# A change to a kernel

A Trainium2 kernel in Tile for eight cores. Each change is traced through the code before it is run; then its result is given, and at the end why.

## The inputs

From the reference program:

~~~python
kernel_name = 'mk_conv_preact_d1_conv_nchw8_9882b9'
_drawn_inputs = setup_float32
def setup_float32(seed: int = 0):
    np.random.seed(seed)
    _w = jnp.asarray
    def _rec_inputs():
        import jax
        import jax.numpy as jnp
        _gk = jax.random.key(0)
        x = -0.000125 + 0.9999 * jax.random.normal(jax.random.fold_in(_gk, 1), (32, 8, 256, 512), jnp.float32)
        return x
    x = _rec_inputs()
    def _L0_conv_setup():
        import jax, jax.numpy as jnp
        import numpy as np
        T, B, N, D = (32, 8, 256, 512)
        TAU = 2.0
        VTH = 1.0
        ALPHA = 4.0
        def _spike(v):
            s = jax.nn.sigmoid(ALPHA * v)
            return s + jax.lax.stop_gradient((v > 0).astype(v.dtype) - s)
        key = jax.random.key(0)
        k0, k1, k2 = jax.random.split(key, 3)
        scale = 1.0 / np.sqrt(D)
        return {'x': jax.random.normal(k0, (T, B, N, D), jnp.float32), 'tr_mx': jnp.zeros((B, N, D), jnp.float32), 'W_lif': jax.random.normal(k1, (D, D), jnp.float32) * scale, 'b_lif': jnp.zeros((D,), jnp.float32), 'W_rec': jax.random.normal(k2, (D, D), jnp.float32) * scale, 'b_rec': jnp.zeros((D,), jnp.float32)}
    _L0_conv_all = _L0_conv_setup()
    _L0_conv_in = {k: v for k, v in _L0_conv_all.items() if k in ('tr_mx', 'W_lif', 'b_lif', 'W_rec', 'b_rec', )}
    del _L0_conv_all
    return {
        "x": x,
        "L0_conv_tr_mx": _L0_conv_in["tr_mx"],
        "L0_conv_W_lif": _L0_conv_in["W_lif"],
        "L0_conv_b_lif": _L0_conv_in["b_lif"],
        "L0_conv_W_rec": _L0_conv_in["W_rec"],
        "L0_conv_b_rec": _L0_conv_in["b_rec"],
    }
def setup_float32(seed=0):
    import zlib
    import numpy as np
    out = dict(_drawn_inputs(seed))
    spreads = {'L0_conv_tr_mx': (0.0, 0.587), 'L0_conv_b_lif': (0.0, 0.1), 'L0_conv_b_rec': (0.0, 0.1)}
    factors = {}
    for name, (base, spread) in spreads.items():
        noise = np.random.default_rng([zlib.crc32(name.encode()), seed]).standard_normal(out[name].shape)
        drawn = base * np.exp(spread * noise) if base else spread * noise
        out[name] = jnp.asarray(drawn.astype(out[name].dtype))
    for name, factor in factors.items():
        out[name] = (out[name] * factor).astype(out[name].dtype)
    return out
def setup_inputs():
    return {k: jnp.asarray(v).astype(jnp.bfloat16) for k, v in setup_float32(0).items()}
~~~

## The kernel

This version passes the check below.

~~~python
import ml_dtypes
import numpy as np
from concourse import bass, mybir
from concourse.libnrt import (
    PhysicalAddress,
    get_dma_mask_from_physical,
    logical_to_physical_core_id,
)
A = mybir.AluOpType
AF = mybir.ActivationFunctionType
ET = mybir.EngineType
BF = mybir.dt.bfloat16
F32 = mybir.dt.float32
T, B, N, D = 32, 8, 256, 512
NARM = 256
RING = 5
EARLY = 12
CHUNK = 2
BATCHES = [1, 1] + [2] * 15
LOCAL = 6
POW = 2
OUTSTANDING = 2
LEAD = 7
XT = 18
def input_shard_spec():
    return {
        "x": (None, ("core_a", "core_b"), None, None),
        "L0_conv_tr_mx": (("core_a", "core_b", "hbm"), None, None),
    }
def _consts():
    c = np.zeros((128, 40), np.float32)
    c[:, 0:32] = 2.0 ** np.arange(32)[None, :]
    c[:, 32] = 1.0
    c[65, 33] = -1.0
    return c
def _constb():
    c = np.zeros((128, 384), np.float32)
    c[:, 0:128] = np.eye(128)
    c[:, [128 + 64, 128 + 65, 128 + 96]] = -1.0
    c[:, [256 + 0, 256 + 32]] = 1.0
    return c.astype(ml_dtypes.bfloat16)
def _sel():
    s = np.zeros((8, 8, 128), np.float32)
    for r in range(8):
        s[r, 2 * (r // 2) : 2 * (r // 2) + 2, :] = 1.0 / (2 * N * D)
    return s.reshape(64, 128)
def kernel(tc, ins, outs):
    nc = tc.nc
    x, out = ins["x"], outs[0]
    consts = nc.inline_tensor(_consts(), name="gn_consts")
    constb = nc.inline_tensor(_constb(), name="gn_constb")
    seld = nc.inline_tensor(_sel(), name="gn_sel")
    batch_of, starts = {}, []
    t0 = 0
    for j, n in enumerate(BATCHES):
        starts.append(t0)
        for t in range(t0, t0 + n):
            batch_of[t] = j
        t0 += n
    with (
        tc.tile_pool(name="const", bufs=1) as cp,
        tc.tile_pool(name="work", bufs=2) as wp,
        tc.tile_pool(name="pst", bufs=1, space=bass.MemoryType.PSUM) as pst,
        tc.tile_pool(name="ps1", bufs=2, space=bass.MemoryType.PSUM) as ps1,
        tc.tile_pool(name="ps2", bufs=2, space=bass.MemoryType.PSUM) as ps2,
        tc.tile_pool(name="pss", bufs=1, space=bass.MemoryType.PSUM) as pss,
    ):
        ring = [cp.tile([128, 8, 2 * D], BF, name=f"ring{i}") for i in range(RING)]
        recvs = {j: cp.tile([8, 2 * n], F32, name=f"recv{j}") for j, n in enumerate(BATCHES) if starts[j] >= LOCAL}
        xs, xo = {}, {}
        cst = cp.tile([128, 40], F32, name="cst")
        onesn = cp.tile([128, 128], F32, name="onesn")
        half = cp.tile([128, 32], F32, name="half")
        cbf = cp.tile([128, 384], BF, name="cbf")
        sel = cp.tile([8, 128], F32, name="sel")
        wlh = [cp.tile([128, 2, D], BF, name=f"wl{k}") for k in range(2)]
        wl = [wlh[k // 2][:, k % 2, :] for k in range(4)]
        ones1 = cp.tile([128, 1], BF, name="ones1")
        both0 = cp.tile([128, 2, 2 * D], BF, name="both0")
        wr = cp.tile([128, 4, D], BF, name="wr")
        bl = cp.tile([1, D], BF, name="bl")
        br = cp.tile([128, 2, D], BF, name="br")
        lst = cp.tile([128, D], BF, name="lst")
        warm = cp.tile([128, 128], BF, name="warm")
        ident = cbf[:, 0:128]
        mem = cp.tile([128, 2 * D], BF, name="mem", tag="xx", bufs=XT)
        for t in range(T):
            if t < EARLY:
                xs[t] = cp.tile([128, 2 * D], BF, name=f"x{t}", tag="xx", bufs=XT)
            else:
                xs[t] = cp.tile([128, 2 * D], BF, name=f"x{t}")
        chunks = [list(range(t, min(T, t + CHUNK))) for t in range(EARLY, T, CHUNK)]
        def load_x(t):
            src = x[t, bass.ds(own, 1)].rearrange("o (p q) d -> p (o q d)", q=2)
            nc.sync.dma_start(out=xs[t][:], in_=src)
        def load_other(t):
            src = x[t, bass.ds(1 - own, 1)].rearrange("o (p q) d -> p (o q d)", q=2)
            xo[t] = wp.tile([128, 2 * D], BF, name=f"xo{t}", tag="xo", bufs=4)
            nc.sync.dma_start(out=xo[t][:], in_=src)
        with (
            tc.collective(
                replica_groups=[list(range(8))],
                shared_outs=[r[:] for r in ring] + [r[:] for r in recvs.values()] + [xs[t][:] for t in range(EARLY, T)],
                sems=len(recvs) + 2 * RING + 2 + len(chunks),
            ) as cc,
            tc.manual_schedule(),
        ):
            sems = list(cc.sems)
            st_sems = {j: sems.pop() for j in recvs}
            arr_sems = [sems.pop() for _ in range(RING)]
            credits = [sems.pop() for _ in range(RING)]
            fed = [sems.pop() for _ in chunks]
            told = sems.pop()
            arr_half = sems.pop()
            parts = {}
            negm, rstd, rs2, R = {}, {}, {}, {}
            def part(j, o=""):
                if (j, o) not in parts:
                    parts[j, o] = cp.tile([128, 2 * BATCHES[j]], F32, name=f"part{o}{j}")
                return parts[j, o]
            def add_up(t, src, o="", on_dve=False):
                j = batch_of[t]
                i = t - starts[j]
                p = part(j, o)[:, i : i + 1]
                if on_dve:
                    jd = wp.tile([128, 2 * D], BF, name="jd", bufs=1)
                    nc.vector.tensor_scalar(jd[:], src[:], 1.0, 0.0, op0=A.mult, op1=A.add, accum_out=p)
                else:
                    ja = wp.tile([128, 2 * D], BF, name="ja", bufs=1)
                    nc.scalar.activation(ja[:], src[:], AF.Identity, accum_out=p)
            summed = {}
            def sum_both(j):
                n = BATCHES[j]
                sums = pss.tile([128, n], F32, name="sums", tag="st")
                todo = [(i, src[starts[j] + i], c) for i in range(n) for src in (xs, xo) for c in range(8)]
                for k, (i, src, c) in enumerate(todo):
                    nc.tensor.matmul(
                        sums[:, i : i + 1],
                        src[:, c * 128 : (c + 1) * 128],
                        ones1[:],
                        start=(k == 0),
                        stop=(k == len(todo) - 1),
                    )
                summed[j] = sums
            def sum_keep(j):
                nc.vector.tensor_copy(part(j)[:, 0 : BATCHES[j]], summed.pop(j)[:])
            def square_up(t, src, o=""):
                j = batch_of[t]
                n, i = BATCHES[j], t - starts[j]
                ja = wp.tile([128, 2 * D], BF, name="ja", bufs=1)
                nc.scalar.activation(ja[:], src[:], AF.Square, accum_out=part(j, o)[:, n + i : n + i + 1])
            def stats_send(j):
                n = BATCHES[j]
                loc = pss.tile([1, 2 * n], F32, name="loc", tag="st")
                nc.tensor.matmul(loc[:], cst[:, 32:33], part(j)[:], start=True, stop=True)
                mine = cp.tile([1, 2 * n], F32, name=f"mine{j}")
                nc.scalar.copy(mine[:], loc[:])
                inc = cc.remote_dma_broadcast_einops(
                    recvs[j][:], mine[:], remote_sem=st_sems[j], repeat="R p f -> S (R p) f"
                )
                cc.wait_inc(st_sems[j], inc, acquire=[recvs[j][:]])
            def stats_finish(j):
                n, s0 = BATCHES[j], starts[j]
                tot = pss.tile([128, 2 * n], F32, name="tot", tag="st")
                if s0 < LOCAL:
                    nc.tensor.matmul(tot[:], onesn[:], part(j)[:], start=True, stop=False)
                    nc.tensor.matmul(tot[:], onesn[:], part(j, "o")[:], start=False, stop=True)
                else:
                    nc.tensor.matmul(tot[:], sel[:], recvs[j][:], start=True, stop=True)
                ms = cp.tile([128, 2 * n], F32, name=f"ms{j}")
                m, e2 = ms[:, 0:n], ms[:, n : 2 * n]
                nm = cp.tile([128, n], F32, name=f"nm{j}")
                ve = cp.tile([128, n], F32, name=f"ve{j}")
                rd = cp.tile([128, n], F32, name=f"rd{j}")
                r2 = cp.tile([128, n], F32, name=f"r2{j}")
                sd = cp.tile([128, n], F32, name=f"sd{j}")
                rr = cp.tile([128, n], BF, name=f"rr{j}")
                for i in range(n):
                    t = s0 + i
                    negm[t] = nm[:, i : i + 1]
                    rstd[t] = rd[:, i : i + 1]
                    rs2[t] = r2[:, i : i + 1]
                    R[t] = rr[:, i : i + 1]
                nc.vector.tensor_copy(ms[:], tot[:])
                yield
                nc.vector.scalar_tensor_tensor(ve[:], m, -1.0, m, op0=A.mult, op1=A.mult)
                nc.vector.tensor_scalar(nm[:], m, -1.0, None, op0=A.mult)
                yield
                nc.vector.tensor_tensor(ve[:], ve[:], e2, op=A.add)
                nc.vector.tensor_copy(rr[64:128, :], ms[64:128, 0:n])
                yield
                nc.vector.tensor_scalar(ve[:], ve[:], 0.0, 1e-5, op0=A.max, op1=A.add)
                nc.vector.tensor_tensor(rr[96:128, :], ms[96:128, 0:n], rr[96:128, :], op=A.subtract)
                if s0 < POW:
                    nc.gpsimd.tensor_tensor(rd[:], ve[:], half[:, 0:n], op=A.pow)
                    yield
                    nc.vector.tensor_tensor(rr[0:64, :], ve[0:64, :], rd[0:64, :], op=A.mult)
                    nc.vector.tensor_tensor(sd[:], ve[:], rd[:], op=A.mult)
                    nc.vector.tensor_tensor(r2[:], rd[:], cst[:, s0 : s0 + n], op=A.mult)
                else:
                    nc.scalar.activation(sd[:], ve[:], AF.Sqrt)
                    yield
                    nc.vector.tensor_copy(rr[0:64, :], sd[0:64, :])
                    nc.vector.reciprocal(rd[:], sd[:])
                    yield
                    nc.vector.tensor_tensor(r2[:], rd[:], cst[:, s0 : s0 + n], op=A.mult)
                nc.vector.tensor_tensor(rr[32:64, :], sd[32:64, :], rr[32:64, :], op=A.subtract)
            pending = []
            def small(k=1):
                for _ in range(k):
                    while pending:
                        try:
                            next(pending[0])
                            break
                        except StopIteration:
                            pending.pop(0)
            half_a, half_b = range(2), range(2, 4)
            xT, xm, p1, g = {}, {}, {}, {}
            state = {}
            def transposed(block):
                pt = pst.tile([128, 4, 256], BF, name="pt")
                for k in range(4):
                    for q in range(2):
                        a = q * D + k * 128
                        nc.tensor.transpose(pt[:, k, q * 128 : (q + 1) * 128], block(slice(a, a + 128)), ident)
                return pt
            def first(t):
                if t == 0:
                    pt = transposed(lambda c: both0[:, bass.ds(own_pe, 1), c].rearrange("p o f -> p (o f)"))
                else:
                    pt = transposed(lambda c: xs[t][:, c])
                xT[t] = cp.tile([128, 4, 256], BF, name=f"xT{t}", tag="xx", bufs=XT)
                i = t - starts[batch_of[t]]
                total = part(batch_of[t])[:, i : i + 1]
                if t == 0:
                    nc.vector.tensor_copy(xT[t][:], pt[:])
                elif t < LOCAL:
                    nc.scalar.activation(xT[t][:], pt[:], AF.Copy)
                else:
                    nc.scalar.activation(xT[t][:], pt[:], AF.Identity, accum_out=total)
            def center(t):
                xm[t] = wp.tile([128, 4, 256], BF, name="xm")
                if t == 0:
                    nc.gpsimd.tensor_scalar(xm[t][:], xT[t][:], negm[t], None, op0=A.add)
                    return
                nc.scalar.activation(xm[t][:], xT[t][:], AF.Identity, bias=negm[t])
            def shifted(t):
                src = xs[t][:]
                if t == 0:
                    src = both0[:, bass.ds(own_pool, 1), :].rearrange("p o f -> p (o f)")
                nc.gpsimd.tensor_tensor(xs[t][:], src, br[:].rearrange("p q d -> p (q d)"), op=A.add)
            def product_raw(t, part=range(4), ks=range(4)):
                if t not in p1:
                    p1[t] = ps1.tile([128, 4, 256], F32, name="p1")
                for e in part:
                    for k in ks:
                        nc.tensor.matmul(
                            p1[t][:, e, :],
                            wl[k][:, e * 128 : (e + 1) * 128],
                            xT[t][:, k, :],
                            start=(k == 0 and e % 2 == 0),
                            stop=False,
                        )
            def product_bias(t):
                for e in range(4):
                    nc.tensor.matmul(
                        p1[t][:, e, :],
                        lst[:, e * 128 : (e + 1) * 128],
                        R[t].broadcast_to([128, 256]),
                        start=False,
                        stop=(e % 2 == 1),
                    )
            def charge(t):
                Y = wp.tile([128, 4, 256], F32, name="Y", bufs=1)
                nc.vector.scalar_tensor_tensor(Y[:], p1[t][:], rs2[t], state["u"][:], op0=A.mult, op1=A.add)
                state["Y"] = Y
            def gate(t):
                g[t] = wp.tile([128, 4, 256], BF, name="g")
                nc.vector.scalar_tensor_tensor(
                    g[t][:], state["Y"][:], float(2.0 ** (t + 1)), xm[t][:], op0=A.is_le, op1=A.mult
                )
            def reset(t):
                u = wp.tile([128, 4, 256], F32, name="u", bufs=1)
                nc.vector.scalar_tensor_tensor(
                    u[:], state["Y"][:], float(2.0 ** (t + 1)), state["Y"][:], op0=A.is_le, op1=A.mult
                )
                state["u"] = u
            p2s = {}
            def second(t, halves=range(2)):
                for q in halves:
                    p2 = ps2.tile([128, D], F32, name="p2")
                    for k in range(4):
                        nc.tensor.matmul(
                            p2[:], g[t][:, k, q * 128 : (q + 1) * 128], wr[:, k, :], start=(k == 0), stop=(k == 3)
                        )
                    p2s[t, q] = p2
            def final(t, q):
                nc.vector.scalar_tensor_tensor(
                    ring[t % RING][:, 0, q * D : (q + 1) * D],
                    p2s.pop((t, q))[:],
                    rstd[t],
                    xs[t][:, q * D : (q + 1) * D],
                    op0=A.mult,
                    op1=A.add,
                )
            def phys(lg, r, par):
                return PhysicalAddress.from_phys(logical_to_physical_core_id(lg - lg % 8 + r, par, trn_type="TRN2"))
            def engines_for(me, peers):
                masks = {i: get_dma_mask_from_physical(me.phys, peers[i].phys) for i in range(1, 8)}
                engs = {}
                for i in sorted(masks, key=lambda i: bin(masks[i]).count("1")):
                    engs[i] = next(e for e in range(16) if masks[i] >> e & 1 and e not in engs.values())
                return engs
            feeds = {c + 4: c for c in range(len(chunks))}
            def ship(t, half=None):
                s, nxt = t % RING, (t + 1) % RING
                slot = ring[s][:] if half is None else ring[s][:, :, half * D : (half + 1) * D]
                arrived = arr_half if half == 0 else arr_sems[s]
                for arm in tc.SwitchCoreId([ET.Pool], n=NARM):
                    lg, par = arm.logical, arm.node_id_4 & 1
                    r = lg % 8
                    peers = [phys(lg, i, par) for i in range(8)]
                    c = feeds.get(t)
                    if c is not None and r == 1:
                        mask = get_dma_mask_from_physical(arm.pa.phys, peers[0].phys)
                        for i in chunks[c]:
                            cc.remote_dma(
                                xs[i][:],
                                xo[i][:],
                                remote_sem=fed[c],
                                pid=peers[0].pnc,
                                routing_id=peers[0].rid,
                                dma_engine_mask=mask,
                            )
                    if c is not None and r == 0:
                        mask = get_dma_mask_from_physical(peers[1].phys, arm.pa.phys)
                        cc.wait_inc(
                            fed[c], len(chunks[c]) * bin(mask).count("1"), acquire=[xs[i][:] for i in chunks[c]]
                        )
                    if r != 0:
                        mask = get_dma_mask_from_physical(arm.pa.phys, peers[0].phys)
                        if t >= RING:
                            cc.wait_inc(credits[s], 1, block_collective=True)
                        cc.remote_dma(
                            slot[:, r, :],
                            slot[:, 0, :],
                            remote_sem=arrived,
                            pid=peers[0].pnc,
                            routing_id=peers[0].rid,
                            dma_engine_mask=mask,
                        )
                    else:
                        if half == 0:
                            cc.wait_entry_barrier(synchronizes=[ring[s][:]])
                        if RING <= t + 1 < T:
                            engs = engines_for(arm.pa, peers)
                            cc.remote_sem_update(
                                credits[nxt],
                                pid=peers[1].pnc,
                                routing_id=peers[1].rid,
                                dma_engine_mask=1 << engs[1],
                                release=[ring[nxt][:]],
                                local_sem=told,
                            )
                            cc.remote_dma_fused(
                                [
                                    bass.RemoteDMATransfer(
                                        dma_engine_mask=1 << engs[i],
                                        srcs=[],
                                        dsts=[
                                            bass.Dst(None, rid=peers[i].rid, pnc=peers[i].pnc, write_sem=credits[nxt].sem)
                                        ],
                                        alu_op=bass.HOSTGEN_ALU_COPY,
                                    )
                                    for i in range(2, 8)
                                ],
                                local_sem=told,
                            )
                        if t == T - 1:
                            cc.wait_inc(told, 7 * (T - RING), block_collective=True)
                        tot = sum(bin(get_dma_mask_from_physical(p.phys, peers[0].phys)).count("1") for p in peers[1:])
                        cc.wait_inc(arrived, tot, acquire=[slot])
            pieces = []
            def store(t, half=None):
                slot = ring[t % RING][:]
                dst = out[t].rearrange("b (p q) d -> p b (q d)", q=2)
                with tc.If(pid == 0):
                    for i in range(2 if half is None else 1):
                        if half is None:
                            part = (slice(None), slice(4 * i, 4 * i + 4), slice(None))
                        else:
                            part = (slice(None), slice(None), slice(half * D, half * D + D))
                        if len(pieces) >= OUTSTANDING:
                            nc.sync.keepalive_nop([nc.sync.lower_ap(pieces[-OUTSTANDING])])
                        nc.sync.dma_start(out=dst[part], in_=slot[part])
                        pieces.append(dst[part])
            wld = ins["L0_conv_W_lif"][:, :].rearrange("(h k p) e -> h p k e", p=128, k=2)
            nc.scalar.dma_start(out=cbf[:], in_=constb[:, :])
            for i in range(2):
                nc.sync.dma_start(out=both0[:, i, :], in_=x[0, i].rearrange("(p q) d -> p (q d)", q=2))
            nc.scalar.dma_start(out=wlh[0][:], in_=wld[0])
            nc.sync.dma_start(out=wlh[1][:], in_=wld[1])
            nc.scalar.dma_start(out=mem[:], in_=ins["L0_conv_tr_mx"][0].rearrange("(p q) d -> p (q d)", q=2))
            nc.gpsimd.dma_start(out=cst[:], in_=consts[:, :])
            nc.gpsimd.dma_start(out=bl[:], in_=ins["L0_conv_b_lif"][:].rearrange("(o d) -> o d", o=1))
            pid = nc.sync.partition_id()
            own = pid % 2
            own_pe = nc.tensor.partition_id() % 2
            own_pool = nc.gpsimd.partition_id() % 2
            nc.vector.memset(warm[:], 0.0)
            nc.vector.memset(onesn[:], 1.0 / (2 * N * D))
            nc.vector.memset(half[:], -0.5)
            nc.vector.memset(ones1[:], 1.0)
            for j in range(1, len(BATCHES) - len(recvs)):
                nc.vector.memset(part(j, "o")[:, 0 : BATCHES[j]], 0.0)
            wact = cp.tile([128, 8], F32, name="wact")
            nc.vector.memset(wact[:], 0.0)
            nc.scalar.activation(wact[:], wact[:], AF.Sqrt)
            load_x(1)
            load_other(1)
            nc.sync.dma_start(out=wr[:], in_=ins["L0_conv_W_rec"][:, :].rearrange("(k p) e -> p k e", p=128))
            nc.sync.dma_start(
                out=br[:],
                in_=ins["L0_conv_b_rec"][:].rearrange("(o q d) -> o q d", o=1, q=1).broadcast_to([128, 2, D]),
            )
            load_x(2)
            load_other(2)
            load_x(3)
            load_other(3)
            nc.sync.dma_start(out=sel[:], in_=seld[bass.ds(pid * 8, 8), :])
            load_x(4)
            load_other(4)
            for t in range(5, EARLY):
                load_x(t)
            def busy(n):
                wps = ps2.tile([128, D], F32, name="p2")
                for _ in range(n):
                    nc.tensor.matmul(wps[:], warm[:], warm[:, 0:1].broadcast_to([128, D]), start=True, stop=True)
            busy(6)
            add_up(0, both0[:, 0, :], "", True)
            square_up(0, both0[:, 0, :])
            add_up(0, both0[:, 1, :], "o", True)
            first(0)
            square_up(0, both0[:, 1, :], "o")
            rows = ps2.tile([128, D], F32, name="p2")
            for k in range(4):
                nc.tensor.matmul(rows[:], cbf[:, 128:256], wl[k], start=(k == 0), stop=False)
            fin = stats_finish(0)
            for _ in range(4):
                next(fin)
            nc.tensor.matmul(rows[:], cbf[0:1, 256:384], bl[:], start=False, stop=True)
            rowh = wp.tile([128, D], BF, name="rowh", tag="jd", bufs=1)
            nc.scalar.copy(rowh[:], rows[:])
            nc.vector.scalar_tensor_tensor(lst[:], rowh[:], cst[:, 33:34], rows[:], op0=A.mult, op1=A.add)
            for _ in fin:
                pass
            center(0)
            product_raw(0, half_a)
            square_up(1, xs[1])
            memt = transposed(lambda c: mem[:, c])
            u0 = wp.tile([128, 4, 256], F32, name="u", bufs=1)
            nc.scalar.activation(u0[:], memt[:], AF.Copy)
            state["u"] = u0
            product_raw(0, half_b)
            product_bias(0)
            square_up(1, xo[1], "o")
            def paced(t):
                if t < 3 or t - 3 >= len(chunks):
                    return
                c = chunks[t - 3]
                nc.sync.keepalive_nop([nc.sync.lower_ap(xm[t][:])])
                with tc.If(pid != 0):
                    for i in c:
                        load_x(i)
                for i in c:
                    xo[i] = wp.tile([128, 2 * D], BF, name=f"xo{i}", tag="xo", bufs=4)
                with tc.If(pid == 1):
                    for i in c:
                        nc.sync.dma_start(out=xo[i][:], in_=x[i, 0].rearrange("(p q) d -> p (q d)", q=2))
            def ship_out(t, half=None):
                ship(t, half)
                store(t, half)
            def finish(t):
                pending.append(stats_finish(batch_of[t]))
                small()
            def square_own(*ts):
                for t in ts:
                    if t < T:
                        square_up(t, xs[t])
            def square_other(t):
                square_up(t, xo[t], "o")
            def take(*ts):
                for t in ts:
                    if t < T:
                        first(t)
            def tell(t):
                if t < T and t >= LOCAL and (t == T - 1 or batch_of[t + 1] != batch_of[t]):
                    stats_send(batch_of[t])
            charge(0)
            first(1)
            sum_both(1)
            sum_keep(1)
            gate(0)
            finish(1)
            shifted(0)
            product_raw(1, half_a)
            second(0, [0])
            small(3)
            square_up(2, xs[2])
            square_up(2, xo[2], "o")
            reset(0)
            center(1)
            small(9)
            final(0, 0)
            ship_out(0, 0)
            product_raw(1, half_b)
            product_bias(1)
            square_own(3)
            take(2)
            sum_both(2)
            sum_keep(2)
            second(0, [1])
            shifted(1)
            square_other(3)
            charge(1)
            gate(1)
            final(0, 1)
            ship_out(0, 1)
            take(3)
            product_raw(2, half_a)
            finish(2)
            small(3)
            product_raw(2, half_b)
            second(1, [0])
            shifted(2)
            square_own(4)
            center(2)
            reset(1)
            small(9)
            product_bias(2)
            second(1, [1])
            take(4)
            final(1, 0)
            square_other(4)
            load_other(5)
            charge(2)
            final(1, 1)
            ship_out(1)
            product_raw(3)
            product_bias(3)
            sum_both(3)
            shifted(3)
            square_own(5)
            gate(2)
            second(2)
            take(5)
            square_other(5)
            sum_keep(3)
            reset(2)
            center(3)
            final(2, 0)
            finish(4)
            shifted(4)
            take(6)
            square_own(6)
            charge(3)
            small(1)
            final(2, 1)
            ship_out(2)
            paced(3)
            product_raw(4)
            take(7)
            gate(3)
            small(2)
            square_own(7)
            center(4)
            second(3, [0])
            tell(7)
            reset(3)
            small(9)
            product_bias(4)
            second(3, [1])
            final(3, 0)
            shifted(5)
            take(8)
            square_own(8)
            charge(4)
            final(3, 1)
            ship_out(3)
            paced(4)
            product_raw(5)
            product_bias(5)
            take(9)
            square_own(9)
            gate(4)
            second(4)
            tell(9)
            center(5)
            reset(4)
            final(4, 0)
            shifted(6)
            take(10)
            square_own(10)
            charge(5)
            final(4, 1)
            ship_out(4)
            paced(5)
            finish(6)
            product_raw(6)
            take(11)
            small(2)
            gate(5)
            small()
            second(5)
            center(6)
            square_own(11)
            reset(5)
            take(12)
            square_own(12)
            tell(11)
            small(9)
            product_bias(6)
            final(5, 0)
            shifted(7)
            for t in range(6, T):
                if t + 2 < T and starts[batch_of[t + 2]] == t + 2:
                    pending.append(stats_finish(batch_of[t + 2]))
                    steps = (1, 1, 2)
                else:
                    steps = (1, 9, 0)
                charge(t)
                small(steps[0])
                final(t - 1, 1)
                small(steps[1])
                ship_out(t - 1)
                paced(t)
                if t + 1 < T:
                    product_raw(t + 1)
                    product_bias(t + 1)
                if t + 2 < T:
                    shifted(t + 2)
                take(t + LEAD)
                square_own(t + LEAD)
                gate(t)
                second(t)
                if t + 1 < T:
                    center(t + 1)
                tell(t + LEAD)
                small(steps[2])
                reset(t)
                final(t, 0)
            final(T - 1, 1)
            ship_out(T - 1)
~~~

## The check

Each version is built for the chip and then run in the instruction-level simulator with its race detector on. The run must end, and the outputs must be finite and agree with the reference within bounds. A version can fail by a data race, a semaphore race, a deadlock, NaN or inf, wrong values, a read of memory that it has not written, or a refusal by the build. The simulator fills memory that was never written with NaN and refuses most reads of bytes that still belong to an earlier tile. Tile gives a tile its slot at its first write; tiles of one tag take their slots in the order in which the code first writes them, while other ready work may be reordered; a deadlock over slots is found when the kernel is built.

## Change 1, to the kernel above

~~~diff
--- before.py
+++ after.py
@@ -17,11 +17,11 @@
 EARLY = 12
 CHUNK = 2
 BATCHES = [1, 1] + [2] * 15
-LOCAL = 6
+LOCAL = 8
 POW = 2
 OUTSTANDING = 2
-LEAD = 7
-XT = 18
+LEAD = 4
+XT = 16
 def input_shard_spec():
     return {
         "x": (None, ("core_a", "core_b"), None, None),
@@ -39,17 +39,17 @@
     c[:, [128 + 64, 128 + 65, 128 + 96]] = -1.0
     c[:, [256 + 0, 256 + 32]] = 1.0
     return c.astype(ml_dtypes.bfloat16)
-def _sel():
-    s = np.zeros((8, 8, 128), np.float32)
-    for r in range(8):
-        s[r, 2 * (r // 2) : 2 * (r // 2) + 2, :] = 1.0 / (2 * N * D)
-    return s.reshape(64, 128)
+def _pick():
+    s = np.zeros((8, 128, 2, 128), np.float32)
+    s[1:, :, 0] = 1.0 / (2 * N * D)
+    s[0, :, 1] = 1.0 / (2 * N * D)
+    return s.reshape(1024, 256)
 def kernel(tc, ins, outs):
     nc = tc.nc
     x, out = ins["x"], outs[0]
     consts = nc.inline_tensor(_consts(), name="gn_consts")
     constb = nc.inline_tensor(_constb(), name="gn_constb")
-    seld = nc.inline_tensor(_sel(), name="gn_sel")
+    pickd = nc.inline_tensor(_pick(), name="gn_pick")
     batch_of, starts = {}, []
     t0 = 0
     for j, n in enumerate(BATCHES):
@@ -66,20 +66,20 @@
         tc.tile_pool(name="pss", bufs=1, space=bass.MemoryType.PSUM) as pss,
     ):
         ring = [cp.tile([128, 8, 2 * D], BF, name=f"ring{i}") for i in range(RING)]
-        recvs = {j: cp.tile([8, 2 * n], F32, name=f"recv{j}") for j, n in enumerate(BATCHES) if starts[j] >= LOCAL}
+        msgs = {j: cp.tile([128, 2 * n], F32, name=f"msg{j}") for j, n in enumerate(BATCHES) if starts[j] >= LOCAL}
         xs, xo = {}, {}
         cst = cp.tile([128, 40], F32, name="cst")
         onesn = cp.tile([128, 128], F32, name="onesn")
         half = cp.tile([128, 32], F32, name="half")
         cbf = cp.tile([128, 384], BF, name="cbf")
-        sel = cp.tile([8, 128], F32, name="sel")
+        pick = cp.tile([128, 256], F32, name="pick")
         wlh = [cp.tile([128, 2, D], BF, name=f"wl{k}") for k in range(2)]
         wl = [wlh[k // 2][:, k % 2, :] for k in range(4)]
         ones1 = cp.tile([128, 1], BF, name="ones1")
         both0 = cp.tile([128, 2, 2 * D], BF, name="both0")
         wr = cp.tile([128, 4, D], BF, name="wr")
         bl = cp.tile([1, D], BF, name="bl")
-        br = cp.tile([128, 2, D], BF, name="br")
+        br = cp.tile([128, 1, D], BF, name="br")
         lst = cp.tile([128, D], BF, name="lst")
         warm = cp.tile([128, 128], BF, name="warm")
         ident = cbf[:, 0:128]
@@ -95,18 +95,18 @@
             nc.sync.dma_start(out=xs[t][:], in_=src)
         def load_other(t):
             src = x[t, bass.ds(1 - own, 1)].rearrange("o (p q) d -> p (o q d)", q=2)
-            xo[t] = wp.tile([128, 2 * D], BF, name=f"xo{t}", tag="xo", bufs=4)
+            xo[t] = wp.tile([128, 2 * D], BF, name=f"xo{t}", tag="xo", bufs=6)
             nc.sync.dma_start(out=xo[t][:], in_=src)
         with (
             tc.collective(
                 replica_groups=[list(range(8))],
-                shared_outs=[r[:] for r in ring] + [r[:] for r in recvs.values()] + [xs[t][:] for t in range(EARLY, T)],
-                sems=len(recvs) + 2 * RING + 2 + len(chunks),
+                shared_outs=[r[:] for r in ring] + [r[:] for r in msgs.values()] + [xs[t][:] for t in range(EARLY, T)],
+                sems=len(msgs) + 2 * RING + 2 + len(chunks),
             ) as cc,
             tc.manual_schedule(),
         ):
             sems = list(cc.sems)
-            st_sems = {j: sems.pop() for j in recvs}
+            st_sems = {j: sems.pop() for j in msgs}
             arr_sems = [sems.pop() for _ in range(RING)]
             credits = [sems.pop() for _ in range(RING)]
             fed = [sems.pop() for _ in chunks]
@@ -128,11 +128,12 @@
                 else:
                     ja = wp.tile([128, 2 * D], BF, name="ja", bufs=1)
                     nc.scalar.activation(ja[:], src[:], AF.Identity, accum_out=p)
-            summed = {}
-            def sum_both(j):
+            summed, comb = {}, {}
+            def sum_up(j):
                 n = BATCHES[j]
                 sums = pss.tile([128, n], F32, name="sums", tag="st")
-                todo = [(i, src[starts[j] + i], c) for i in range(n) for src in (xs, xo) for c in range(8)]
+                srcs = (xs, xo) if starts[j] < LOCAL else (xo,)
+                todo = [(i, src[starts[j] + i], c) for i in range(n) for src in srcs for c in range(8)]
                 for k, (i, src, c) in enumerate(todo):
                     nc.tensor.matmul(
                         sums[:, i : i + 1],
@@ -142,31 +143,30 @@
                         stop=(k == len(todo) - 1),
                     )
                 summed[j] = sums
-            def sum_keep(j):
-                nc.vector.tensor_copy(part(j)[:, 0 : BATCHES[j]], summed.pop(j)[:])
+            def combine(j):
+                n = BATCHES[j]
+                comb[j] = cp.tile([128, 2 * n], F32, name=f"comb{j}")
+                if starts[j] < LOCAL:
+                    nc.vector.tensor_copy(comb[j][:, 0:n], summed.pop(j)[:])
+                else:
+                    nc.vector.tensor_tensor(comb[j][:, 0:n], summed.pop(j)[:], part(j)[:, 0:n], op=A.add)
+                nc.vector.tensor_tensor(comb[j][:, n : 2 * n], part(j)[:, n : 2 * n], part(j, "o")[:, n : 2 * n], op=A.add)
             def square_up(t, src, o=""):
                 j = batch_of[t]
                 n, i = BATCHES[j], t - starts[j]
                 ja = wp.tile([128, 2 * D], BF, name="ja", bufs=1)
                 nc.scalar.activation(ja[:], src[:], AF.Square, accum_out=part(j, o)[:, n + i : n + i + 1])
-            def stats_send(j):
-                n = BATCHES[j]
-                loc = pss.tile([1, 2 * n], F32, name="loc", tag="st")
-                nc.tensor.matmul(loc[:], cst[:, 32:33], part(j)[:], start=True, stop=True)
-                mine = cp.tile([1, 2 * n], F32, name=f"mine{j}")
-                nc.scalar.copy(mine[:], loc[:])
-                inc = cc.remote_dma_broadcast_einops(
-                    recvs[j][:], mine[:], remote_sem=st_sems[j], repeat="R p f -> S (R p) f"
-                )
-                cc.wait_inc(st_sems[j], inc, acquire=[recvs[j][:]])
             def stats_finish(j):
                 n, s0 = BATCHES[j], starts[j]
                 tot = pss.tile([128, 2 * n], F32, name="tot", tag="st")
-                if s0 < LOCAL:
+                if s0 == 0:
                     nc.tensor.matmul(tot[:], onesn[:], part(j)[:], start=True, stop=False)
                     nc.tensor.matmul(tot[:], onesn[:], part(j, "o")[:], start=False, stop=True)
+                elif s0 < LOCAL:
+                    nc.tensor.matmul(tot[:], onesn[:], comb[j][:], start=True, stop=True)
                 else:
-                    nc.tensor.matmul(tot[:], sel[:], recvs[j][:], start=True, stop=True)
+                    nc.tensor.matmul(tot[:], pick[:, 0:128], comb[j][:], start=True, stop=False)
+                    nc.tensor.matmul(tot[:], pick[:, 128:256], msgs[j][:], start=False, stop=True)
                 ms = cp.tile([128, 2 * n], F32, name=f"ms{j}")
                 m, e2 = ms[:, 0:n], ms[:, n : 2 * n]
                 nm = cp.tile([128, n], F32, name=f"nm{j}")
@@ -245,10 +245,11 @@
                     return
                 nc.scalar.activation(xm[t][:], xT[t][:], AF.Identity, bias=negm[t])
             def shifted(t):
-                src = xs[t][:]
+                dst = xs[t][:].rearrange("p (q d) -> p q d", q=2)
+                src = dst
                 if t == 0:
-                    src = both0[:, bass.ds(own_pool, 1), :].rearrange("p o f -> p (o f)")
-                nc.gpsimd.tensor_tensor(xs[t][:], src, br[:].rearrange("p q d -> p (q d)"), op=A.add)
+                    src = both0[:, bass.ds(own_pool, 1), :].rearrange("p o (q d) -> p (o q) d", q=2)
+                nc.gpsimd.tensor_tensor(dst, src, br[:].broadcast_to([128, 2, D]), op=A.add)
             def product_raw(t, part=range(4), ks=range(4)):
                 if t not in p1:
                     p1[t] = ps1.tile([128, 4, 256], F32, name="p1")
@@ -311,7 +312,8 @@
                 for i in sorted(masks, key=lambda i: bin(masks[i]).count("1")):
                     engs[i] = next(e for e in range(16) if masks[i] >> e & 1 and e not in engs.values())
                 return engs
-            feeds = {c + 4: c for c in range(len(chunks))}
+            feeds = {2 * c + 6: c for c in range(len(chunks))}
+            news = {starts[j] - 3: j for j in msgs}
             def ship(t, half=None):
                 s, nxt = t % RING, (t + 1) % RING
                 slot = ring[s][:] if half is None else ring[s][:, :, half * D : (half + 1) * D]
@@ -321,6 +323,20 @@
                     r = lg % 8
                     peers = [phys(lg, i, par) for i in range(8)]
                     c = feeds.get(t)
+                    j = news.get(t)
+                    if j is not None and r == 1:
+                        mask = get_dma_mask_from_physical(arm.pa.phys, peers[0].phys)
+                        cc.remote_dma(
+                            msgs[j][:],
+                            comb[j][:],
+                            remote_sem=st_sems[j],
+                            pid=peers[0].pnc,
+                            routing_id=peers[0].rid,
+                            dma_engine_mask=mask,
+                        )
+                    if j is not None and r == 0:
+                        mask = get_dma_mask_from_physical(peers[1].phys, arm.pa.phys)
+                        cc.wait_inc(st_sems[j], bin(mask).count("1"), acquire=[msgs[j][:]])
                     if c is not None and r == 1:
                         mask = get_dma_mask_from_physical(arm.pa.phys, peers[0].phys)
                         for i in chunks[c]:
@@ -411,8 +427,8 @@
             nc.vector.memset(onesn[:], 1.0 / (2 * N * D))
             nc.vector.memset(half[:], -0.5)
             nc.vector.memset(ones1[:], 1.0)
-            for j in range(1, len(BATCHES) - len(recvs)):
-                nc.vector.memset(part(j, "o")[:, 0 : BATCHES[j]], 0.0)
+            for j in msgs:
+                nc.vector.memset(msgs[j][:], 0.0)
             wact = cp.tile([128, 8], F32, name="wact")
             nc.vector.memset(wact[:], 0.0)
             nc.scalar.activation(wact[:], wact[:], AF.Sqrt)
@@ -421,16 +437,17 @@
             nc.sync.dma_start(out=wr[:], in_=ins["L0_conv_W_rec"][:, :].rearrange("(k p) e -> p k e", p=128))
             nc.sync.dma_start(
                 out=br[:],
-                in_=ins["L0_conv_b_rec"][:].rearrange("(o q d) -> o q d", o=1, q=1).broadcast_to([128, 2, D]),
+                in_=ins["L0_conv_b_rec"][:].rearrange("(o q d) -> o q d", o=1, q=1).broadcast_to([128, 1, D]),
             )
             load_x(2)
             load_other(2)
             load_x(3)
             load_other(3)
-            nc.sync.dma_start(out=sel[:], in_=seld[bass.ds(pid * 8, 8), :])
-            load_x(4)
-            load_other(4)
-            for t in range(5, EARLY):
+            nc.sync.dma_start(out=pick[:], in_=pickd[bass.ds(pid * 128, 128), :])
+            for t in range(4, 7):
+                load_x(t)
+                load_other(t)
+            for t in range(7, EARLY):
                 load_x(t)
             def busy(n):
                 wps = ps2.tile([128, D], F32, name="p2")
@@ -464,19 +481,20 @@
             product_raw(0, half_b)
             product_bias(0)
             square_up(1, xo[1], "o")
+            def load_rest(*ts):
+                for t in ts:
+                    with tc.If(pid != 0):
+                        load_other(t)
             def paced(t):
-                if t < 3 or t - 3 >= len(chunks):
+                if t < 5 or t % 2 == 0 or (t - 5) // 2 >= len(chunks):
                     return
-                c = chunks[t - 3]
+                c = chunks[(t - 5) // 2]
                 nc.sync.keepalive_nop([nc.sync.lower_ap(xm[t][:])])
                 with tc.If(pid != 0):
                     for i in c:
                         load_x(i)
-                for i in c:
-                    xo[i] = wp.tile([128, 2 * D], BF, name=f"xo{i}", tag="xo", bufs=4)
-                with tc.If(pid == 1):
                     for i in c:
-                        nc.sync.dma_start(out=xo[i][:], in_=x[i, 0].rearrange("(p q) d -> p (q d)", q=2))
+                        load_other(i)
             def ship_out(t, half=None):
                 ship(t, half)
                 store(t, half)
@@ -493,13 +511,10 @@
                 for t in ts:
                     if t < T:
                         first(t)
-            def tell(t):
-                if t < T and t >= LOCAL and (t == T - 1 or batch_of[t + 1] != batch_of[t]):
-                    stats_send(batch_of[t])
+            first(1)
+            sum_up(1)
             charge(0)
-            first(1)
-            sum_both(1)
-            sum_keep(1)
+            combine(1)
             gate(0)
             finish(1)
             shifted(0)
@@ -517,121 +532,152 @@
             product_bias(1)
             square_own(3)
             take(2)
-            sum_both(2)
-            sum_keep(2)
             second(0, [1])
+            sum_up(2)
             shifted(1)
             square_other(3)
             charge(1)
             gate(1)
+            combine(2)
+            finish(2)
             final(0, 1)
             ship_out(0, 1)
             take(3)
-            product_raw(2, half_a)
-            finish(2)
+            product_raw(2)
             small(3)
-            product_raw(2, half_b)
-            second(1, [0])
+            second(1)
             shifted(2)
             square_own(4)
             center(2)
             reset(1)
             small(9)
             product_bias(2)
-            second(1, [1])
             take(4)
             final(1, 0)
             square_other(4)
-            load_other(5)
+            load_other(7)
             charge(2)
             final(1, 1)
             ship_out(1)
+            load_rest(8)
             product_raw(3)
             product_bias(3)
-            sum_both(3)
             shifted(3)
             square_own(5)
+            square_other(5)
             gate(2)
             second(2)
+            sum_up(3)
+            center(3)
+            reset(2)
+            final(2, 0)
+            combine(3)
             take(5)
-            square_other(5)
-            sum_keep(3)
-            reset(2)
-            center(3)
-            final(2, 0)
+            shifted(4)
+            charge(3)
             finish(4)
-            shifted(4)
-            take(6)
-            square_own(6)
-            charge(3)
-            small(1)
             final(2, 1)
             ship_out(2)
-            paced(3)
+            load_rest(9)
+            small()
+            gate(3)
             product_raw(4)
-            take(7)
-            gate(3)
             small(2)
-            square_own(7)
+            square_own(6)
             center(4)
-            second(3, [0])
-            tell(7)
+            second(3)
             reset(3)
             small(9)
             product_bias(4)
-            second(3, [1])
+            square_other(6)
+            take(6)
             final(3, 0)
             shifted(5)
-            take(8)
-            square_own(8)
             charge(4)
             final(3, 1)
             ship_out(3)
-            paced(4)
+            load_rest(10)
             product_raw(5)
             product_bias(5)
-            take(9)
-            square_own(9)
+            square_own(7)
+            square_other(7)
             gate(4)
             second(4)
-            tell(9)
+            sum_up(4)
             center(5)
+            take(7)
             reset(4)
             final(4, 0)
+            combine(4)
             shifted(6)
-            take(10)
-            square_own(10)
+            square_own(8)
             charge(5)
+            finish(6)
             final(4, 1)
             ship_out(4)
+            load_rest(11)
             paced(5)
-            finish(6)
+            small()
+            gate(5)
             product_raw(6)
-            take(11)
             small(2)
-            gate(5)
-            small()
+            center(6)
+            square_other(8)
+            square_own(9)
             second(5)
-            center(6)
-            square_own(11)
             reset(5)
-            take(12)
-            square_own(12)
-            tell(11)
             small(9)
             product_bias(6)
+            square_other(9)
+            take(8)
+            sum_up(5)
             final(5, 0)
+            combine(5)
             shifted(7)
-            for t in range(6, T):
-                if t + 2 < T and starts[batch_of[t + 2]] == t + 2:
-                    pending.append(stats_finish(batch_of[t + 2]))
-                    steps = (1, 1, 2)
-                else:
-                    steps = (1, 9, 0)
+            charge(6)
+            final(5, 1)
+            ship_out(5)
+            product_raw(7)
+            product_bias(7)
+            take(9)
+            square_own(10)
+            gate(6)
+            second(6)
+            center(7)
+            square_other(10)
+            reset(6)
+            final(6, 0)
+            finish(8)
+            small(9 - 6)
+            shifted(8)
+            take(10)
+            charge(7)
+            small()
+            final(6, 1)
+            small(9)
+            ship_out(6)
+            paced(7)
+            product_raw(8)
+            product_bias(8)
+            take(11)
+            square_own(11)
+            gate(7)
+            second(7)
+            center(8)
+            square_other(11)
+            sum_up(6)
+            reset(7)
+            final(7, 0)
+            combine(6)
+            shifted(9)
+            for t in range(8, T):
+                fresh = t + 2 < T and starts[batch_of[t + 2]] == t + 2
                 charge(t)
-                small(steps[0])
+                if not fresh:
+                    small()
                 final(t - 1, 1)
-                small(steps[1])
+                if not fresh:
+                    small(9)
                 ship_out(t - 1)
                 paced(t)
                 if t + 1 < T:
@@ -645,9 +691,15 @@
                 second(t)
                 if t + 1 < T:
                     center(t + 1)
-                tell(t + LEAD)
-                small(steps[2])
+                if t + LEAD < T:
+                    square_other(t + LEAD)
                 reset(t)
                 final(t, 0)
+                if fresh:
+                    finish(t + 2)
+                    small(3)
+                elif t + LEAD < T:
+                    sum_up(batch_of[t + LEAD])
+                    combine(batch_of[t + LEAD])
             final(T - 1, 1)
             ship_out(T - 1)
~~~

### Trace

1. Hunks in order.
- Constants: LOCAL 6→8, LEAD 7→4, XT 18→16 (tag "xx").
- `_sel` becomes `_pick`: [1024, 256], one 128-row block per core.
- `recvs` [8, 2n] become `msgs` [128, 2n], for starts of 8 and later. `sel` becomes `pick` [128, 256], and `br` shrinks to [128, 1, D].
- Tag "xo" goes from 4 to 6 slots. `shared_outs`, `sems` and `st_sems` follow `msgs`.
- `sum_both`/`sum_keep` become `sum_up`/`combine`, which write `comb{j}`. `stats_send` and `tell` go.
- `stats_finish` reads `comb` and `msgs`. `shifted` uses a broadcast `br`.
- `feeds` is now 2c+6. `news` adds a remote copy of `comb[j]` from core 1 to core 0 at starts[j]-3.
- The part-"o" memsets go, and `msgs` memsets arrive.
- Loads: 4..6 of both halves; `load_rest` runs under `tc.If(pid != 0)`; `paced` uses odd t from 5.
- The hand-written opening and the main loop are reordered around `take`, `sum_up`, `combine`, `finish`.

2. `br` and `shifted`. `br[:].broadcast_to([128, 2, D])` repeats a size-one dim as a zero element step along the partition; dst and src are [128, 2, 512]. All operands are SBUF, which GpSimd may touch. The tensor `out=br[:]` is [128, 1, D] on both sides of its DMA. Closed.

3. Space. XT gives back two 2 KiB tiles and "xo" takes two. `br` saves 1 KiB and `pick` adds 512 B over `sel`; `msgs` and `comb` are 8 or 16 bytes of columns each before padding. Growth is small.

4. Can tag "xx" with 16 slots deadlock? First writes are mem, x1..x11, xT0, xT1, x0, xT2, xT3, xT4. At `take(4)` x1..x11 are live (11), plus xT2, xT3 and xT4, and at most xT1: 15 of 16. Freed slots (mem, xT0, x0) serve xT3 and xT4. A strict rotation would hang the earlier code: with 18 slots xT12 would wait on x7 while `center(7)` sat behind it on ScalarE. Slots therefore come from the free ones. Later `take(t+4)` keeps fewer alive. No cycle here.

5. Tag "xo", 6 slots: xo1..xo6 fill them at the start. xo7 needs a release of xo1, last read by `sum_up(1)`, and xo8 of xo2, last read by `sum_up(2)`; both are earlier in the code. xo12/xo13 at `paced(5)` follow `square_other(7)` and `sum_up(4)`. xo14/xo15 at `paced(7)` follow `sum_up(5)`. Slots do not deadlock.

6. What does core 0 read in xo8? The write is `with tc.If(pid != 0): load_other(t)` from `load_rest(8)`, so core 0 skips the DMA. The read, `square_other(8)`, is unconditional: `square_up(t, xo[t], "o")` on ScalarE, and `sum_up(5)` reads it on TensorE as well. On core 0 the bytes are whatever an earlier xo tile, such as xo2, left there. The numbers would be harmless: `s[0, :, 1]` is the only nonzero block for core 0, so `pick[:, 0:128]` is zero and stale finite sums are multiplied by zero. The bytes, however, still belong to the earlier tile when read as xo8, and the simulator refuses such a read. No line writes xo8 on core 0. This is a fault independent of timing.

7. `part(j)` columns under `combine`. For starts of 8 and later, `nc.vector.tensor_tensor(comb[j][:, 0:n], summed.pop(j)[:], part(j)[:, 0:n], op=A.add)` reads the own-half sums. Their only writer is `first(t)` for t ≥ LOCAL, through `accum_out=total`. Batches start at 0, 1, 2, 4, 6, 8, so j=5 holds t = 8 and 9. The opening runs `square_other(9)`, `take(8)`, `sum_up(5)`, `final(5, 0)`, `combine(5)`, and only later, after `product_bias(7)`, `take(9)`. So `part(5)[:, 1]` has no writer before the read. `square_own(9)` writes column n+1 = 3 only. The removed memsets covered the "o" parts, not this one. The column is unwritten, NaN in the simulator, on all eight cores. A second fault, also certain.

8. Other trips of the same pattern. `combine(6)` (t = 10, 11) follows `take(10)` and `take(11)`, and in the loop at t=9 `take(13)` precedes `combine(7)`, with `take(12)` at t=8. At t=27 `take(31)` precedes `combine(16)`. `combine(1)`..`combine(4)` use the `s0 < LOCAL` branch, reading squares: `square_other(7)` and `square_own(7)` precede `combine(4)`. Only j=5 is early.

9. PSUM tag "st", one slot. `sums` is drained by `combine` before each next `tot`: `sum_up(4)`, `combine(4)`, `finish(6)`; and `sum_up(6)`, `combine(6)`, then `finish(10)` at loop t=8. `combine` has one PSUM input only, which VectorE allows. Closed.

10. `msgs` on core 0. `nc.vector.memset(msgs[j][:], 0.0)` runs inside the collective, and core 1 writes the same bytes at ship(5), ahead of that ship's `credits` wait. Only the entry barrier could order them; whether its ready signal follows the memset is not shown. A possible race, left open.

11. `feeds`. xo12/xo13 load at `paced(5)`, are sent at ship(6), and `take(12)` comes at t=8 after ship(7). The last chunk, c=9, is sent at ship(24), and `take(30)` is at t=26. In order.

12. Weighing. Two reads without a proper writer hold on every schedule. Core 0's `square_other(8)` comes first in the code, just after ship(4), and reads a slot still owned by an earlier xo tile. `combine(5)` follows, reading `part(5)[:, 1]` before `take(9)` writes it. The memset race is only possible, and its remote write comes later. The version is expected to fail on a read of unwritten or stale bytes; NaN on the way is the alternative symptom of the second.

Verdict before the run: it reads memory that it has not written, or goes out of bounds (chance of passing: 4 in 100).

### Result

The version read memory that it had not written, or went out of bounds.

~~~text
concourse.bass_interp.WorkerFailure: Worker process crashed during simulation: 4 (exit code 1), 5 (exit code 1), 7 (exit code 1)
Worker 4 raised RuntimeError: Attempt to read data for sbuf tensor part5_2196 (id: 173) accessed memory that's partially uninitialized
(The other workers' errors are in this exception's `raised`, and on stderr.)
~~~

## Why change 1 failed

Another version passed the same check. Against the failing version:

~~~diff
--- before.py
+++ after.py
@@ -93,9 +93,10 @@
         def load_x(t):
             src = x[t, bass.ds(own, 1)].rearrange("o (p q) d -> p (o q d)", q=2)
             nc.sync.dma_start(out=xs[t][:], in_=src)
+        xo_ring = [cp.tile([128, 2 * D], BF, name=f"xo{i}") for i in range(6)]
         def load_other(t):
             src = x[t, bass.ds(1 - own, 1)].rearrange("o (p q) d -> p (o q d)", q=2)
-            xo[t] = wp.tile([128, 2 * D], BF, name=f"xo{t}", tag="xo", bufs=6)
+            xo[t] = xo_ring[t % 6]
             nc.sync.dma_start(out=xo[t][:], in_=src)
         with (
             tc.collective(
@@ -132,7 +133,7 @@
             def sum_up(j):
                 n = BATCHES[j]
                 sums = pss.tile([128, n], F32, name="sums", tag="st")
-                srcs = (xs, xo) if starts[j] < LOCAL else (xo,)
+                srcs = (xs, xo) if starts[j] < EARLY else (xo,)
                 todo = [(i, src[starts[j] + i], c) for i in range(n) for src in srcs for c in range(8)]
                 for k, (i, src, c) in enumerate(todo):
                     nc.tensor.matmul(
@@ -146,7 +147,7 @@
             def combine(j):
                 n = BATCHES[j]
                 comb[j] = cp.tile([128, 2 * n], F32, name=f"comb{j}")
-                if starts[j] < LOCAL:
+                if starts[j] < EARLY:
                     nc.vector.tensor_copy(comb[j][:, 0:n], summed.pop(j)[:])
                 else:
                     nc.vector.tensor_tensor(comb[j][:, 0:n], summed.pop(j)[:], part(j)[:, 0:n], op=A.add)
@@ -234,7 +235,7 @@
                 total = part(batch_of[t])[:, i : i + 1]
                 if t == 0:
                     nc.vector.tensor_copy(xT[t][:], pt[:])
-                elif t < LOCAL:
+                elif t < EARLY:
                     nc.scalar.activation(xT[t][:], pt[:], AF.Copy)
                 else:
                     nc.scalar.activation(xT[t][:], pt[:], AF.Identity, accum_out=total)
@@ -422,13 +423,15 @@
             pid = nc.sync.partition_id()
             own = pid % 2
             own_pe = nc.tensor.partition_id() % 2
-            own_pool = nc.gpsimd.partition_id() % 2
+            pid_pool = nc.gpsimd.partition_id()
+            own_pool = pid_pool % 2
             nc.vector.memset(warm[:], 0.0)
             nc.vector.memset(onesn[:], 1.0 / (2 * N * D))
             nc.vector.memset(half[:], -0.5)
             nc.vector.memset(ones1[:], 1.0)
-            for j in msgs:
-                nc.vector.memset(msgs[j][:], 0.0)
+            with tc.If(pid_pool != 0):
+                for j in msgs:
+                    nc.gpsimd.memset(msgs[j][:], 0.0)
             wact = cp.tile([128, 8], F32, name="wact")
             nc.vector.memset(wact[:], 0.0)
             nc.scalar.activation(wact[:], wact[:], AF.Sqrt)
~~~

The message names `part5`, "partially uninitialized". Batch 5 holds t = 8 and 9. Column 0 or 1 of `part(5)` is written only by `first(8)` or `first(9)`, through `accum_out=total`, as t ≥ `LOCAL`. The opening runs `take(8)`, `sum_up(5)`, `final(5, 0)`, `combine(5)`; `take(9)` comes only after `product_bias(7)`. So `combine(5)` reads `part(5)[:, 1]`, in `part(j)[:, 0:n]`, with no writer before it; columns 2 and 3 have theirs from `square_own(8)` and `square_own(9)`. Code and message agree: in this kernel the read of `part(5)[:, 1]` had to follow its writer in code order, and it does not. The kernel before the change had `take(9)` ahead of `tell(9)`.

The repair puts `starts[j] < EARLY` in `sum_up` and `combine`, so batches 5 and 6 sum `xs` and `xo` on TensorE and `combine` copies that; `first` uses a plain Copy for t < `EARLY`. `shifted(8)` comes later, so `xs` is still raw: a cure.

By the code a chip would be harmed (not run): `comb[5]` would take leftover bytes for the own-half sum of t = 9, and core 1 sends `comb[5]` to core 0.

The trace's two other suspects, of steps 6 and 10, are gone from the passing version: `xo_ring[t % 6]` leaves core 0 reading its own old tile, times zero, and core 0 no longer clears `msgs`.

The trace in hindsight. The forecast was right. Step 7 decided it: `combine(5)` before `take(9)`, column 1 of `part(5)`; the message confirms the tile on worker 4, and workers 5 and 7 crashed too, without a printed text. Step 8 misquotes a test, since the line in `combine` is `starts[j] < LOCAL`, the same condition as `s0 < LOCAL`. Recounted: batch 5 is t = 8, 9; `combine(7)` at t = 9; chunk 9 sent at ship(24).

Two doubts stay open. The core 0 read of `xo8` in step 6, ranked first in step 12, is not in the message; how a skipped write inside `tc.If` counts is not printed, so it is not run. The `msgs` memset race of step 10 is likewise not run; the repair removes both.

To carry over. When a hand-ordered pipeline replaces its statistics path, list for each column that a combining step reads the call that writes it, and check that every time step of a two-step batch has made that call earlier in the code.
